# A change to a kernel

A Trainium2 kernel in raw Bass. Each change is traced through the code before it is run; then its result is given, and at the end why.

## The inputs

From the reference program:

~~~python
kernel_name = 'mk_macaron_d1_jaxref_r8_1a96ea'
~~~

The reference program's inputs, by name, type and shape:

~~~text
L0_attn_x: float32 [2, 1024, 128]
L0_attn_W_dkv: float32 [128, 32]
L0_attn_W_uk: float32 [32, 512]
L0_attn_W_uv: float32 [32, 512]
L0_attn_W_dq: float32 [128, 64]
L0_attn_W_uq: float32 [64, 512]
L0_attn_W_qr: float32 [64, 256]
L0_attn_W_kr: float32 [128, 32]
L0_attn_W_out: float32 [512, 128]
L0_attn_idx_wq: float32 [128, 256]
L0_attn_idx_wk: float32 [128, 64]
L0_attn_idx_w: float32 [4]
L0_attn_raw_delta: float32 [16]
L0_ffn_w_qkv: float32 [128, 384]
L0_ffn_w_o: float32 [128, 128]
L0_ffn_g1: float32 [128]
L0_ffn_b1: float32 [128]
L0_ffn_wg: float32 [128, 8]
L0_ffn_w1: float32 [8, 128, 512]
L0_ffn_bb1: float32 [8, 512]
L0_ffn_w2: float32 [8, 512, 128]
L0_ffn_bb2: float32 [8, 128]
L0_ffn_g2: float32 [128]
L0_ffn_b2: float32 [128]
~~~

## The kernel

This version passes the check below. Parts that the changes do not touch are left out, as marked.

~~~python
from contextlib import ExitStack
import numpy as np
import concourse.bass as bass
from concourse import mybir
F32 = mybir.dt.float32
BF16 = mybir.dt.bfloat16
F32R = mybir.dt.float32r
U32 = mybir.dt.uint32
F16 = mybir.dt.float16
ALU = mybir.AluOpType
ACT = mybir.ActivationFunctionType
AX_X = mybir.AxisListType.X
P = 128
B, L, D = 2, 1024, 128
TOK = B * L
NT = TOK // P
TB = L // P
BANK = 512
NG = TOK // BANK
H, HD = 16, 8
PAIRS = B * H // 2
# ... lines 22 to 33 left out
NH, DH, DC, DCQ, DR = 8, 64, 32, 64, 32
NIH = 4
LW, KTS = 64, 96
NSEL = KTS - LW
HALF = DR // 2
BT = 16
NB = B * L // BT
GB = BT // 4
PHASES = B * TB // 2
# ... lines 43 to 48 left out
ROWKV = 2 * DR + DC
ROWG = ROWKV + DC
SCALE2 = float((DH + DR) ** -0.5)
# ... lines 52 to 55 left out
def place(i):
    q, r = divmod(i, PER)
    far = (r // 2) % 2 == 0
    return q, far, (far_tile if far else near_tile)(q), 2 * (r // 4) + r % 2
# ... lines 60 to 65 left out
def onehots():
    units = []
    for i in range(NB):
        q, far, tile, k = place(i)
        if not far:
# ... lines 71 to 74 left out
def scores_of(s):
    return tile_of(s) % TB * P + LW
def index_units():
    units = []
    for q in range(PHASES):
        base = PER * (q - 1) - SHIFT
        for half in range(2):
            units += [(base - 5 + 2 * half + h // 2, 2 * q, half, h) for h in range(NIH)]
        units += [(base + 4 + h // 2, 2 * q + 1, 0, h) for h in range(NIH)]
# ... lines 84 to 96 left out
INDEX = index_units()
# ... lines 98 to 118 left out
    at, out = 0, []
# ... lines 120 to 131 left out
def constants():
    f = np.float32
    q, k = np.arange(P)[:, None], np.arange(P)[None, :]
    sel = LW + np.arange(NSEL)[None, :]
    override = sel > q
    sign = np.where(np.arange(P) % DR < HALF, -1.0, 1.0)[:, None]
# ... lines 138 to 147 left out
def block_masks():
    g, h, t = (a.reshape(-1, 1) for a in np.meshgrid(np.arange(BT // 4), np.arange(NH), np.arange(4), indexing="ij"))
    k, tok = np.arange(P)[None, :], 4 * g + t
    own = np.where(k // NSEL == t, 0.0, -NEG)
    valid = [(k >= 16 * r + tok + 1) & (k <= 16 * r + tok + LW) for r in range(4)] + [np.broadcast_to(k >= LW, (P, P))]
    return np.ascontiguousarray(np.concatenate([np.concatenate([np.where(v, 0.0, -NEG), own], 1) for v in valid], 1).astype(np.float32))
def rotations():
    theta = (1.0 / np.float32(10000.0) ** (np.float32(2.0) * np.arange(HALF, dtype=np.float32) / np.float32(DR))).astype(np.float32)
    th = np.tile(theta.astype(np.float64), P // HALF)[:, None]
    t = np.arange(L)
    sign = np.where(np.arange(P) % DR < HALF, -1.0, 1.0)[:, None]
    tabs = []
    for pos in (t, np.where(t < LW, t, 2 * t - (LW - 1))):
# ... lines 161 to 164 left out
    at, off = {}, 0
    for n, v in constants().items():
        at[n] = (off, v.shape[1])
        off += v.shape[1]
    return at, off
def build(nc, ins, const_ap, rot_ap, mask_ap, out):
    at, width = const_layout()
    ffn = {n[7:]: a for n, a in ins.items() if n.startswith("L0_ffn_")}
    attn = {n[8:]: a for n, a in ins.items() if n.startswith("L0_attn_")}
    q_rows = nc.dram_tensor("q_rows", (PAIRS, 2, PARTS, HD, L), F32, kind="Internal").ap()
    k_rows = nc.dram_tensor("k_rows", (PAIRS, 2, HD, PARTS, L), F32, kind="Internal").ap()
    zero_rows = nc.dram_tensor("zero_rows", (MAXROWS, L), F32, kind="Internal").ap()
    wt_rows = nc.dram_tensor("wt_rows", (E, TOK), F32, kind="Internal").ap()
    kv_rows = nc.dram_tensor("kv_rows", (B * L, ROWG), F32, kind="Internal").ap()
    idx_rows = nc.dram_tensor("idx_rows", (PHASES, P * NSEL), F16, kind="Internal").ap()
    with ExitStack() as ctx:
        def sb(name, shape, dt=F32):
            return ctx.enter_context(nc.sbuf_tensor(name, shape, dt))
        def sem(name):
            return ctx.enter_context(nc.semaphore(name))
# ... lines 185 to 213 left out
        WKV = sb("WKV", [P, 2 * DR + DC])
        WIQ = sb("WIQ", [P, NIH * DH])
        WIK = sb("WIK", [P, 2 * DH])
        WDQ = sb("WDQ", [P, DCQ])
        WQR = sb("WQR", [DCQ, NH * DR])
        AQ = sb("AQ", [DCQ, NH * DC])
        MO = sb("MO", [P, NH * DC // P, D])
        idx_w = sb("idx_w", [P, NIH])
        delta_col = sb("delta_col", [P, 6])
        RT = sb("RT", [P, NSEL])
        maskb = sb("maskb", [P, 5, 2 * P], BF16)
        sg, sgp, aw = (sb(n, [P, NIH]) for n in ("sg", "sgp", "aw"))
# ... lines 226 to 263 left out
        QB = [view("ffn", (L,), F32R) for i in range(RING)]
        KB = [view("ffn", (L,), F32R) for i in range(RING)]
# ... lines 266 to 277 left out
        QALL = view("sel", (NH, TOK))
        OA = QALL[0:DC]
        RAW = QALL.rearrange("p h t -> p (h t)")
        ROT = QALL[:, NH // 2:, L:]
        CQ = QALL[0:DCQ, NH // 2:NH // 2 + 2, 0:L]
        KL = view("sel", (B, LW + L))
# ... lines 284 to 286 left out
        QT = [view("sel", (L,)) for i in range(2)]
# ... lines 288 to 290 left out
        OAX = view("oax", (NH * DC // P, TOK))
# ... lines 292 to 295 left out
        SC = [view("sel", (L,)) for i in range(2)]
# ... lines 297 to 301 left out
        views["early"] = views["sel"] - 4 * GB * ROWG
        KVR = view("early", (NT, 2 * DR))
        T1 = view("early", (L,))
        KTR, KTB = (QALL[P // 2:, NH // 2 + 2 * i:NH // 2 + 2 * i + 2, 0:L] for i in range(2))
# ... lines 306 to 308 left out
        MU, QRD, QRL = ([t[:, i * L:(i + 1) * L] for i in range(2)] for t in (ATTf, HNf, XNf))
# ... lines 310 to 331 left out
        zeroed, zero_stored, cut_done = (sem(n) for n in ("zeroed", "zero_stored", "cut_done"))
        v_done, va_ready = sem("v_done"), sem("va_ready")
        rows_spilled = [sem(f"rows_spilled{b}") for b in range(B)]
        rows_loaded = [sem(f"rows_loaded{i}") for i in range(RING)]
        s1_done, max_done, top_ready, mb_ready, mt_done, mt_ready, maxrow_loaded = (sem(n) for n in ("s1_done", "max_done", "top_ready", "mb_ready", "mt_done", "mt_ready", "maxrow_loaded"))
        st_done, exp_done, pv_done, ot_ready, o_turned, att_done = (sem(n) for n in ("st_done", "exp_done", "pv_done", "ot_ready", "o_turned", "att_done"))
        o_done, gate_done, lg_ready, eg_ready, w8_ready = (sem(n) for n in ("o_done", "gate_done", "lg_ready", "eg_ready", "w8_ready"))
        w8_turned, wt_ready, b2_done, acc0_ready = (sem(n) for n in ("w8_turned", "wt_ready", "b2_done", "acc0_ready"))
        a_done, gelu_done, y_done, acc_done = (sem(n) for n in ("a_done", "gelu_done", "y_done", "acc_done"))
        xr1_ready, xr2_ready, split_done, hr2_done, sum_ready, sum_turned = (sem(n) for n in ("xr1_ready", "xr2_ready", "split_done", "hr2_done", "sum_ready", "sum_turned"))
        wt_stored = sem("wt_stored")
        wb_loaded = [sem(f"wb_loaded{i}") for i in range(2)]
        ew_loaded = [sem(f"ew_loaded{i}") for i in range(2)]
        x_ready = sem("x_ready")
        stored = sem("stored")
        raw_loaded, uqk_turned, uqk_ready, prep_done, prep_ready = (sem(n) for n in ("raw_loaded", "uqk_turned", "uqk_ready", "prep_done", "prep_ready"))
        delta_loaded, sig_ready, ang_ready, trig_ready = (sem(n) for n in ("delta_loaded", "sig_ready", "ang_ready", "trig_ready"))
        qi_done, qi_ready, ki_done, ki_ready = (sem(n) for n in ("qi_done", "qi_ready", "ki_done", "ki_ready"))
# ... lines 350 to 356 stand in the diff
        ix_done, ix_out, sc_used, far_ready, near_ready, idx_ready = (sem(n) for n in ("ix_done", "ix_out", "sc_used", "far_ready", "near_ready", "idx_ready"))
        idx_stored, oh_ready = sem("idx_stored"), sem("oh_ready")
        idxb_loaded = [sem(f"idxb_loaded{half}") for half in range(2)]
        gathered = [sem(f"gathered{i}") for i in range(GR)]
        gt_done, gts_ready, s_done, min_ready, pb_ready = (sem(n) for n in ("gt_done", "gts_ready", "s_done", "min_ready", "pb_ready"))
        inverse_ready, pn_ready = sem("inverse_ready"), sem("pn_ready")
        tp_done, pts_ready, ob_done, oa_ready = (sem(n) for n in ("tp_done", "pts_ready", "ob_done", "oa_ready"))
        oa_moved = [sem(f"oa_moved{b}") for b in range(B)]
        mix_done = sem("mix_done")
        EXP0, PV0, ATT0, GELU0, Y0, ACC0, MAX0, OTURN0, OT0 = S_RING, len(GROUPS), 2, 4, 2, 2, S_RING, 1, 1
        block = ctx.enter_context(nc.Block())
        w1_d, w2_d = ffn["w1"], ffn["w2"].rearrange("e (c p) d -> e p c d", p=P)
        def sp_rows(sp, c, it, buf):
            g = PAIRS * c
            if not isinstance(it, int) or c:
                sp.wait_ge(pv_done, PV0 + len(GROUPS) * (g + it - RING + 1))
            pair = slice(it, it + 1) if isinstance(it, int) else bass.ds(it, 1)
            for s in range(2):
                r = TILE * s
                q = q_rows[pair, s].rearrange("a r d t -> (a r d) t").unsqueeze(1).broadcast_to([PARTS * HD, PARTS, L])
                k = k_rows[pair, s].rearrange("a d r t -> (a d r) t").unsqueeze(0).broadcast_to([PARTS, PARTS * HD, L])
# ... lines 378 to 391 left out
        def sp_spill(sp, c, b):
            sp.wait_ge(low_done, 8 * c + 8 // B * (b + 1))
            pairs, t = slice(b * (PAIRS // B), (b + 1) * (PAIRS // B)), slice(b * L, (b + 1) * L)
# ... lines 395 to 442 left out
        def sp_sel_loads(sp):
            sp.wait_ge(w_loaded, 16 * 10)
            for dst, src in ((WKV[:, 0:DR], attn["W_kr"]), (WKV[:, DR:DR + HALF], attn["W_kr"][:, HALF:]),
                             (WKV[:, DR + HALF:2 * DR], attn["W_kr"][:, 0:HALF]), (WKV[:, 2 * DR:], attn["W_dkv"]),
# ... lines 447 to 451 left out
                sp.dma_start(delta_col[x * HALF:(x + 1) * HALF, 0:1], attn["raw_delta"].rearrange("(i a) -> i a", a=1)).then_inc(delta_loaded, 16)
            sp.dma_start(bb1[:, :, :], ffn["bb1"].rearrange("e (f p) -> p e f", p=P), allow_slow_non_contiguous=True).then_inc(bb1_loaded, 16)
        def sp_near(sp, q):
            sp.wait_ge(near_ready, q + 1)
            sp.dma_start(idx_rows[q:q + 1].rearrange("a (p k) -> p (a k)", k=NSEL), bidh[:, q % 2, :]).then_inc(idx_stored, 16)
            sp.wait_ge(idx_stored, 16 * (q + 1))
            if q == 0:
                sp.wait_ge(kt_c, 4)
            for half in range(2):
                if q:
                    sp.wait_ge(oh_ready, len([i for i, c in ONEHOTS if i < q * PER - PER // 2 * (1 - half)]))
                k = slice(half * 4 * BANK, (half + 1) * 4 * BANK)
                sp.dma_start(IDXB[:, k], idx_rows[q][k].partition_broadcast(P)).then_inc(idxb_loaded[half], 16)
        def sp_moved(sp, q):
            sp.wait_ge(oa_ready, 4 * (q + 1))
            for tile in (far_tile(q), near_tile(q)):
                t = slice(tile * P, (tile + 1) * P)
                for h in range(NH):
                    sp.dma_start(OAX[h % 4 * DC:(h % 4 + 1) * DC, h // 4, t], OA[:, h, t]).then_inc(oa_moved[q // 4], 16)
# ... lines 471 to 476 stand in the diff
                for h in range(4):
                    sp.dma_start(QALL[row:row + DC, 4 * g + h, b * L:(b + 1) * L], src[n % 2][h * DC:(h + 1) * DC, :]).then_inc(q_placed[n % 2], 16)
        def sp_sel(sp):
            sp.wait_ge(x_ready, 1)
            for dst, src in ((RAW[0:DCQ, 0:NH * DH], attn["W_uq"]), (RAW[0:DC, NH * DH:2 * NH * DH], attn["W_uk"]),
                             (RAW[0:DC, 2 * NH * DH:3 * NH * DH], attn["W_uv"])):
                sp.dma_start(dst, src).then_inc(raw_loaded, 16)
            sp.dma_start(WOUT, attn["W_out"].rearrange("(j p) d -> p j d", p=P)).then_inc(raw_loaded, 16)
            sp.dma_start(MASKF, mask_ap).then_inc(mask_loaded, 16)
            sp.dma_start(ROT, rot_ap).then_inc(rot_loaded, 16)
            sp_round(sp, 0)
            sp.wait_ge(kv_ready, 1)
            sp.wait_ge(padded, 1)
            for b in range(B):
                sp.dma_start(kv_rows[b * L:(b + 1) * L].rearrange("(t p) n -> p t n", p=P),
                             KVS[:, b * TB:(b + 1) * TB, :]).then_inc(kv_stored, 16)
            for b in range(B):
                t = b * TB
                sp.dma_start(KV64[0:LW, t + 1:t + TB, :], KVS[LW:P, t:t + TB - 1, 2 * DR:ROWKV]).then_inc(kv64_loaded, 16)
                sp.dma_start(KV64[LW:P, t:t + TB, :], KVS[0:LW, t:t + TB, 2 * DR:ROWKV]).then_inc(kv64_loaded, 16)
                sp.dma_start(KV64[0:LW, t, :], KVS[0:LW, t, 2 * DR:ROWKV]).then_inc(kv64_loaded, 16)
            sp_round(sp, 1)
            sp_near(sp, 0)
            for n in range(B, 2 * B):
# ... lines 501 to 514 left out
        def pool_rstd(pool, n):
            for k in range(2):
                h = slice(k * NT // 2, (k + 1) * NT // 2)
# ... lines 518 to 547 left out
        def pool_maxrows(pool, c, it):
# ... lines 549 to 556 left out
            pool.tensor_scalar(parts[0], rowmax[:, :, :], -1.0, None, ALU.mult)
            pool.tensor_scalar(maxrest[:, :, :], rowmax[:, :, :], -1.0, None, ALU.mult)
# ... lines 559 to 578 left out
            for u in range(HALFWAY, UNITS):
                pool_cut(pool, c, it, buf, u)
            if left >= 1:
                for u in range(HALFWAY):
                    pool_cut(pool, c, it + 1, (buf + 1) % RING, u)
            if left >= 2:
                pool_maxrows(pool, c, it + 2)
        def pool_sel(pool):
            pool_rstd(pool, 3)
            pool.wait_ge(x_ready, 1)
            pool.wait_ge(xn_ready, NG * 2)
            pool.memset(KVS[:, :, ROWKV:], 1.0)
            pool.drain()
            pool.memset(KL[0:P // 2, :, :], 0.0)
            pool.memset(KL[P // 2:, :, 0:LW], 0.0)
            pool.drain()
            pool.memset(RT[P // 2:, :], 1.0)
            pool.wait_ge(mask_loaded, 16)
            pool.drain()
# ... lines 598 to 603 stand in the diff
                    d = 8 * q + k
                    if d == 4:
                        pool.wait_ge(qr_ready, 2 * 2 * B)
                    if d >= GR:
                        pool.wait_ge(ob_done, position(d - GR) + 1)
                    if k == 0:
                        pool.wait_ge(idx_ready, 3 * (q + 1))
                        pool.wait_ge(ix_out, IX_AT[2 * q, None, None] + 1)
                    for g in range(GB):
# ... lines 613 to 618 stand in the diff
                for t in range(4):
                    m = pe.transpose(bank[g][:, t * P:(t + 1) * P], tile(4 * g + t), ident)
                m.then_inc(turned, 1)
        def pe_pass1(pe, c, it, buf, u, visit, slot):
            n = PAIRS * c + it
            if u == 0:
                pe.wait_ge(rows_loaded[buf], ROW_LOADS * (PAIRS // RING * c + visit + 1))
            at = 0
            for j, (qt, k0, blocks) in enumerate(PASS1[u]):
                for s in range(2):
                    r = slice(TILE * s, TILE * (s + 1))
                    q = QPLACE[qt]
                    m = pe.matmul(bank[2 * slot + s][:, at * P:(at + blocks) * P], QB[buf][r, q * P:(q + 1) * P],
                                  KB[buf][r, k0 * P:(k0 + blocks) * P], start=(j == 0), stop=True, skip_group_check=True)
                at += blocks
            if PASS1[u][0][0] == PASS1[u][0][1]:
                for h in range(2):
                    for s in range(2):
                        r, w = slice(TILE * s, TILE * (s + 1)), slice(TILE * (1 - h), TILE * (3 - h))
# ... lines 638 to 645 left out
        def pe_scores(pe, c, it, buf, u, left):
# ... lines 647 to 656 left out
            for j, (g, kc, p, at) in enumerate(places(u)):
                for s in range(2):
                    r = slice(TILE * s, TILE * (s + 1))
# ... lines 660 to 715 left out
        def pe_ffn(pe, c):
            n_turn = (0, 4)[c]
            pe_turn(pe, lambda t: XN[:, t, :], n_turn, xn_ready, NG * 2 * c)
            for n in range(8):
                b, k = n // 4, n % 4
                if k == 0:
                    pe.wait_ge(xt_ready, NG * n_turn + NG // B * (b + 1))
                if n >= 4:
                    pe.wait_ge(low_done, 8 * c + n - 3)
                x = XT[:, b * L:(b + 1) * L].rearrange("p (t q) -> p t q", q=P)
# ... lines 726 to 788 left out
        def run_steps(eng, step, c):
            per = PAIRS // B // RING
            for b in range(B):
                n = per - (b == B - 1)
                with eng.Fori(0, n) as i:
                    for k in range(RING):
                        step(eng, c, b, i * RING + b * (PAIRS // B) + k, k, PAIRS, i + b * per)
            for k in range(RING):
                step(eng, c, B - 1, PAIRS - RING + k, k, RING - 1 - k, B * per - 1)
# ... lines 798 to 819 left out
        def pe_sel(pe):
            pe.wait_ge(sel_w_loaded, 16 * 10)
            pe.wait_ge(raw_loaded, 16 * 4)
            for j in range(NH // 2):
                pe.transpose(bank[4][:, j * DCQ:(j + 1) * DCQ], RAW[0:DCQ, j * P:(j + 1) * P], ident[0:DCQ, 0:DCQ])
            for k in range(2):
                for j in range(NH // 2):
                    o = (k + 1) * NH * DH + j * P
# ... lines 828 to 830 left out
            for h in range(NH):
                r, j = slice((h % 2) * DH, (h % 2 + 1) * DH), h // 2
                pe.matmul(bank[6 + h % 2][0:DCQ, j * DC:(j + 1) * DC], UQT[r, j, :], UKT[r, j, :], start=True, stop=True)
            for h in range(NH):
                r, j = slice((h % 2) * DH, (h % 2 + 1) * DH), h // 2
                m = pe.matmul(bank[4][h % 4 * DC:(h % 4 + 1) * DC, h // 4 * D:(h // 4 + 1) * D], UVT[r, j, :], WOUT[r, j, :],
                              start=True, stop=True)
            m.then_inc(prep_done, 1)
            pe_turn(pe, lambda t: XN[:, t, :], 3, xn_ready, NG)
            pe.wait_ge(prep_ready, 3)
            pe.wait_ge(xt_ready, NG * 4)
            for n in range(4):
                pe.matmul(bank[4 + n][0:DCQ, :], WDQ[:, :], XT[:, n * BANK:(n + 1) * BANK], start=True, stop=True).then_inc(cq_done, 1)
            pe.wait_ge(cq_ready, 4)
            pe_raw_queries(pe, 0)
            for n in range(8):
                if n >= 4:
                    pe.wait_ge(qi_ready, n - 3)
                pe.matmul(bank[(0, 1, 4, 5)[n % 4]][:, :], WIQ[:, (n % 2) * P:(n % 2 + 1) * P], XT[:, (n // 2) * BANK:(n // 2 + 1) * BANK],
                          start=True, stop=True).then_inc(qi_done, 1)
            for n in range(4):
                pe.wait_ge(qi_ready, n + 5)
# ... lines 853 to 861 stand in the diff
                else:
                    pe.wait_ge(kv_c, q - 1)
                for t in range(4):
# ... lines 865 to 874 stand in the diff
                else:
                    pe.wait_ge(kt_c, n - 1)
                pe.matmul(bank[2 + n % 2][0:ROWKV, :], WKV[:, :], XT[:, n * BANK:(n + 1) * BANK], start=True, stop=True).then_inc(kt_done, 1)
            pe_index(pe, INDEX[IX_AT[0, None, None]])
            pe_swap(pe, 1)
            pe.wait_ge(kt_c, 4)
            pe_raw_queries(pe, 2)
            pe_raw_queries(pe, 3)
            pe_swap(pe, 2)
            pe_swap(pe, 3)
            for u in INDEX:
                if u[0] < 0 and u[1] == 2:
                    pe_index(pe, u)
            pe.wait_ge(qr_ready, 2 * 2 * B)
            pe.wait_ge(qt_ready, 2 * 2 * B)
            for i in range(2):
                pe.wait_ge(q_placed[i], 16 * 16 * B)
            pe.wait_ge(kv64_loaded, 16 * 3 * B)
            pe.wait_ge(kl_ready, 1)
# ... lines 894 to 909 left out
            for gq in range(NG):
                if gq % (NG // B) == 0:
                    pe.wait_ge(oa_moved[gq // (NG // B)], 16 * NH * TB)
                for t in range(4):
                    tile = 4 * gq + t
                    for x in range(NH * DC // P):
                        m = pe.matmul(bank[gq][:, t * P:(t + 1) * P], OAX[:, x, tile * P:(tile + 1) * P], MO[:, x, :],
                                      start=(x == 0), stop=(x == NH * DC // P - 1))
                m.then_inc(mix_done, 1)
        def pe_raw_queries(pe, n):
            g, b = n // B, n % B
            for half in range(2):
                blk = slice(half * BANK, (half + 1) * BANK)
                if n >= 3:
                    pe.wait_ge(qt_ready, 2 * (n - 1) + half + 1)
                pe.matmul(bank[2 + half][:, :], AQ[:, g * P:(g + 1) * P], CQ[:, b, blk], start=True, stop=True).then_inc(qt_done, 1)
                if n >= 1:
                    pe.wait_ge(mu_ready, 2 * (n - 1) + half + 1)
                pe.matmul(bank[6 + half][:, :], WQR[:, g * P:(g + 1) * P], CQ[:, b, blk], start=True, stop=True).then_inc(mu_done, 1)
        def pe_swap(pe, n):
            for half in range(2):
                if n >= 1:
                    pe.wait_ge(qr_ready, 2 * n)
                pe.wait_ge(mu_ready, 2 * n + half + 1)
                pe.matmul(bank[4 + half][:, :], cst("swap"), MU[n % 2][:, half * BANK:(half + 1) * BANK], start=True, stop=True)\
                  .then_inc(mus_done, 1)
        def pe_index(pe, unit):
# ... lines 937 to 947 left out
            r = slice((h % 2) * DH, (h % 2 + 1) * DH)
            lo, hi = half * BANK, min(scores_of(s), (half + 1) * BANK)
            pe.matmul(o[:, 0:hi - lo], QI[r, h // 2, tile * P:(tile + 1) * P], KI[r, b * L + lo:b * L + hi],
                      start=True, stop=True).then_inc(ix_done, 1)
        def pe_keys(pe, x):
            q, far, tile, k = place(x)
# ... lines 954 to 956 left out
            if far:
# ... lines 958 to 969 left out
        def pe_scored(pe, x):
            q, far, tile, k = place(x)
# ... lines 972 to 974 left out
            b, w0 = tile // TB, tile % TB * P + (LW if k >= 4 else 0)
            pe.wait_ge(qs_ready, x // 2 + 1)
            qs = QS[x // 2 % 2][:, x % 2 * P:(x % 2 + 1) * P]
            pe.matmul(o[:, 0:P], qs, KL[:, b, w0:w0 + P], start=True, stop=True)
# ... lines 979 to 984 left out
        def pe_turned(pe, x):
            q, far, tile, k = place(x)
# ... lines 987 to 991 left out
            if not far:
                for g in range(GB):
                    m = pe.transpose(bank[6][:, 2 * P + g * DC:2 * P + (g + 1) * DC],
                                     GTS[x % 3][2 * DR:ROWKV, g * P:(g + 1) * P], ident[2 * DR:ROWKV, 2 * DR:ROWKV])
            m.then_inc(tp_done, 1)
        def pe_mixed(pe, x):
            q, far, tile, k = place(x)
# ... lines 999 to 1004 left out
            pe.matmul(o, KVS[:, tile, 2 * DR:ROWKV] if k >= 4 else KV64[:, tile, :], pts[:, 0:P], start=True, stop=True)
            for g in range(GB):
                rows = G[(8 * q + k) % GR][:, g, 2 * DR:ROWKV] if far else pts[:, 2 * P + g * DC:2 * P + (g + 1) * DC]
# ... lines 1008 to 1048 left out
        def act_ffn(act, c):
            n_turn = (0, 4)[c]
            act_turn(act, n_turn)
            for n in range(8):
                act.wait_ge(qk_done, 8 * c + n + 1)
                b, k = n // 4, n % 4
                t = b * L + k % 2 * BANK
                act.activation((qparts, kparts)[k // 2][:, 0, t:t + BANK], bank[4 + k][:, :], ACT.Copy).then_inc(high_done, 1)
            for g in range(NG):
                act.wait_ge(v_done, NG * c + g + 1)
                b, t0 = 4 * g // TB, 4 * g % TB
                for t in range(4):
                    dst = VA[:, b * (PAIRS // B):(b + 1) * (PAIRS // B), :, t0 + t, 0:HD].rearrange("p a s d -> p (a s) d")
# ... lines 1062 to 1094 left out
        def act_log(act, tensors):
            act.drain()
            for t in tensors:
                act.activation(t, t, ACT.Exp, scale=-1.0)
            act.drain()
            for t in tensors:
                m = act.activation(t, t, ACT.Ln, bias=1.0)
            return m
        def act_sel(act):
            act.wait_ge(delta_loaded, 16 * 8)
            act.activation(delta_col[:, 1:2], delta_col[:, 0:1], ACT.Exp, scale=-1.0).then_inc(sig_ready, 1)
            act.wait_ge(uqk_turned, 1)
            act.activation(UQT.rearrange("p a b -> p (a b)"), bank[4][:, 0:NH // 2 * DCQ], ACT.Copy).then_inc(uqk_ready, 1)
            act.activation(UKT.rearrange("p a b -> p (a b)"), bank[5][:, 0:NH // 2 * DC], ACT.Copy).then_inc(uqk_ready, 1)
            act.activation(UVT.rearrange("p a b -> p (a b)"), bank[5][:, NH // 2 * DC:NH * DC], ACT.Copy).then_inc(uqk_ready, 1)
            act.wait_ge(prep_done, 1)
            for k in range(2):
                act.activation(AQ[:, :].rearrange("p (j s c) -> p s j c", s=2, c=DC)[:, k],
                               bank[6 + k][0:DCQ, 0:NH // 2 * DC].rearrange("p (j c) -> p j c", c=DC), ACT.Copy).then_inc(prep_ready, 1)
            act.activation(MO[:, :, :].rearrange("p a d -> p (a d)"), bank[4][:, 0:NH * DC // P * D], ACT.Copy).then_inc(prep_ready, 1)
            act.wait_ge(ang_ready, 1)
            act.activation(delta_col[:, 3:5], delta_col[:, 1:3], ACT.Sin).then_inc(trig_ready, 1)
            act_turn(act, 3)
            for n in range(4):
                act.wait_ge(cq_done, n + 1)
                act.activation(CQ[:, n // 2, (n % 2) * BANK:(n % 2 + 1) * BANK], bank[4 + n][0:DCQ, :], ACT.Copy).then_inc(cq_ready, 1)
            act_round(act, 0)
# ... lines 1122 to 1128 stand in the diff
            early = [u for u in INDEX if u[0] < 0 and u[1] < 2 and u[2] is not None]
            for u in early[0:NIH]:
                act_index(act, u)
            for q in range(4):
                act.wait_ge(kv_done, q + 1)
                src = bank[2 + q % 2][:, :].rearrange("p (t n) -> p t n", n=P)
                rows = slice(4 * q, 4 * q + 4)
# ... lines 1136 to 1146 stand in the diff
                act.activation(KTB[:, b, t:t + BANK], o[0:2 * DR, :], ACT.Abs)
                act.activation(KL[2 * DR:ROWKV, b, LW + t:LW + t + BANK], o[2 * DR:ROWKV, :], ACT.Copy)
                act.activation(KTR[:, b, t:t + BANK], o[0:2 * DR, :], ACT.Relu).then_inc(kt_c, 1)
            act_log(act, (KTB,)).then_inc(kt_log, 1)
            act_index(act, INDEX[IX_AT[0, None, None]])
            for n in range(B, 2 * B):
                act_round(act, n)
                act_log(act, (MU[n % 2],)).then_inc(mu_log, 1)
            for u in INDEX:
                if u[0] < 0 and u[1] == 2:
                    act_index(act, u)
            for i in range(2):
                act.wait_ge(q_placed[i], 16 * 16 * B)
            act_queries(act, 0)
            act_queries(act, 1)
            for x in range(2):
                act_weights(act, x)
            act_scaled(act, 0)
            for i in range(NB):
# ... lines 1166 to 1172 left out
                for u in INDEX:
                    if u[0] == i:
                        act_index(act, u)
        def act_round(act, n):
            if n >= 2:
                act.wait_ge(q_placed[n % 2], 16 * 16 * (n // 2))
            for half in range(2):
                act.wait_ge(qt_done, 2 * n + half + 1)
                act.activation(QT[n % 2][:, half * BANK:(half + 1) * BANK], bank[2 + half][:, :], ACT.Identity, scale=-SCALE2).then_inc(qt_ready, 1)
            if n >= 2:
                act.wait_ge(qr_ready, 2 * (n - 1))
            for half in range(2):
                act.wait_ge(mu_done, 2 * n + half + 1)
                act.activation(MU[n % 2][:, half * BANK:(half + 1) * BANK], bank[6 + half][:, :], ACT.Abs)
        def act_index(act, unit):
            _, s, half, h = unit
            v = IX_AT[s, half, h]
            act.wait_ge(ix_done, v + 1)
            o = bank[v % 2]
            if half is None:
                q = s // 2
                src = o[0:NSEL, 0:P].rearrange("p (g t) -> p t g", t=4)
                for t in range(4):
                    m = act.activation(IDX[t * NSEL:(t + 1) * NSEL, q, :], src[:, t, :], ACT.Copy)
                    m.then_inc(ix_out if t == 3 else idx_ready, 1)
                return
            n = min(scores_of(s), (half + 1) * BANK) - half * BANK
            r = SCORED.index(v)
            if r >= 4:
                act.wait_ge(sc_used, r - 3)
            m = act.activation(RL[r % 4][:, 0:n], o[:, 0:n], ACT.Relu, scale=aw[:, h:h + 1])
            if h == NIH - 1:
                act.drain()
                m = act.activation(RL[r % 4][:, 0:n], RL[r % 4][:, 0:n], ACT.Identity, scale=sg[:, h:h + 1])
            m.then_inc(ix_out, 1)
        def act_queries(act, j):
# ... lines 1209 to 1212 left out
            act.activation(QS[j % 2].rearrange("p (g h t) -> p g h t", h=NH, t=4),
                           QALL[:, :, t0:t0 + 2 * BT].rearrange("p h (g t) -> p g h t", t=4), ACT.Copy).then_inc(qs_ready, 1)
        def act_turned(act, x):
            far = place(x)[1]
# ... lines 1217 to 1219 left out
            n = 2 * P if far else 3 * P
# ... lines 1221 to 1230 left out
        def dve_norm(dve, src, dst, n, done):
            for k, h in enumerate(dve_sums(dve, src)):
                dve.wait_ge(rstd_ready, 2 * n + k + 1)
                for t in h:
                    m = dve.tensor_scalar(dst[:, t, :], src[:, t, :], mv[:, t, 0:1], rstd[:, t:t + 1], ALU.subtract, ALU.mult)
                    if done is not None and t % 4 == 3:
                        m.then_inc(done, 1)
        def dve_sums(dve, src):
            halves = [range(h * NT // 2, (h + 1) * NT // 2) for h in range(2)]
            for h in halves:
# ... lines 1241 to 1246 left out
                dve.tensor_scalar(vareps[:, h[0]:h[-1] + 1], mv[:, h[0]:h[-1] + 1, 1], FFN_EPS, None, ALU.add).then_inc(var_ready, 1)
# ... lines 1248 to 1275 left out
        def dve_outputs(dve, c, b, it):
# ... lines 1277 to 1281 left out
            att = ATT[:, :, :].rearrange("p t d -> p (t d)")[:, b * L:(b + 1) * L].rearrange("p (h t d) -> p h t d", h=2, d=D)
            for s in range(2):
                m = dve.tensor_tensor(att[:, :, :, bass.ds((it - b * TB) * (2 * HD) + s * HD, HD)], o[:, s, :, :, 0:HD],
                                      rsum[:, s, :, :].unsqueeze(3).broadcast_to([P, 2, 4, HD]), ALU.mult)
# ... lines 1286 to 1292 left out
        def dve_split(dve, c, e, buf, visit):
            dve.wait_ge(ew_loaded[buf], 32 * (E // 2 * c + 1 + visit))
            for w, parts in ((W1[buf], W1R[buf]), (W2[buf], W2R[buf])):
                dve.tensor_scalar(parts[0][...], w, 1.0, None, ALU.mult)
# ... lines 1297 to 1300 left out
        def dve_expert(dve, c, e, buf, visit, last):
            for tb in range(NG + 1):
# ... lines 1303 to 1308 left out
                if tb >= 1:
                    t, k = slice((tb - 1) * BANK, tb * BANK), (tb - 1) % 2
# ... lines 1311 to 1313 left out
                    dve.tensor_tensor(YW[k], bank[4 + k][:, :], WB[buf][:, t], ALU.mult).then_inc(acc_done, 1)
                    dve.drain()
                    m = dve.tensor_tensor(ACC[:, t], ACC[:, t], YW[k], ALU.add)
# ... lines 1317 to 1320 left out
        def dve_ffn(dve, c):
            ln = (0, 4)[c]
            dve_norm(dve, X, XN, ln, xn_ready)
            if c == 0:
# ... lines 1325 to 1330 left out
                dve.tensor_tensor(half_ident[:, TILE:2 * TILE], ident[:, 0:TILE], ident[:, TILE:], ALU.add)
                dve.tensor_copy(mask_steps[:, TILE:2 * TILE], cst("mask_qk")).then_inc(masks_ready, 1)
            for n in range(8):
                b, k = n // 4, n % 4
                t = slice(b * L + k % 2 * BANK, b * L + (k % 2 + 1) * BANK)
# ... lines 1336 to 1347 left out
            for gq in range(NG):
                dve.wait_ge(o_done, NG * c + gq + 1)
                dve.tensor_tensor(XN[:, 4 * gq:4 * gq + 4, :], XN[:, 4 * gq:4 * gq + 4, :],
                                  bank[4 + gq][:, :].rearrange("p (t d) -> p t d", d=D), ALU.add)
# ... lines 1352 to 1354 left out
            if c == 0:
                dve.tensor_scalar(gains[:, 2:, :], gains[:, 2:, :], 0.5, None, ALU.mult)
                dve.drain()
            for g in range(NG):
                t = slice(4 * g, 4 * g + 4)
                dve.tensor_tensor(X[:, t, :], X[:, t, :], gains[:, 3, :].unsqueeze(1).broadcast_to([P, 4, D]), ALU.add)
            for g in range(NG):
                t = slice(g * BANK, (g + 1) * BANK)
# ... lines 1363 to 1372 left out
            dve.tensor_reduce(g16[:, 1, :], lg[:, :, :], AX_X, ALU.add)
# ... lines 1374 to 1376 left out
            dve.tensor_tensor(pr[:, :, :], lg[:, :, :], per_tile(1), ALU.mult)
# ... lines 1378 to 1383 left out
            dve.tensor_tensor(g16[:, 2, :], top8[:, :, 0], top8[:, :, 1], ALU.add)
# ... lines 1385 to 1392 left out
            for k in range(2):
                dve.tensor_tensor(oh[:, k, :, :], oh[:, k, :, :], top8[:, :, k:k + 1].broadcast_to([P, NT, E]), ALU.mult)
            dve.drain()
            dve.tensor_tensor(oh[:, 0, :, :], oh[:, 0, :, :], oh[:, 1, :, :], ALU.add)
            dve.drain()
            dve.tensor_tensor(W8[:, :, :], oh[:, 0, :, :], per_tile(2), ALU.mult).then_inc(w8_ready, 1)
            dve.wait_ge(acc0_ready, NG * (c + 1))
            for k, op in ((0, ALU.mult), (1, ALU.add)):
# ... lines 1401 to 1406 left out
            for gq in range(NG):
                s = slice(4 * gq, 4 * gq + 4)
                dve.wait_ge(sum_turned, NG * c + gq + 1)
                dve.tensor_tensor(HN[:, s, :], HN[:, s, :], bank[gq][:, :].rearrange("p (t d) -> p t d", d=D), ALU.add)
            dve.drain()
            halves = dve_sums(dve, HN)
            for t in range(NT):
                dve.scalar_tensor_tensor(XN[:, t, :], HN[:, t, :], mv[:, t, 0:1], gains[:, 2, :], ALU.subtract, ALU.mult)
            for k, h in enumerate(halves):
                dve.wait_ge(rstd_ready, 2 * (ln + 2) + k + 1)
                dve.drain()
                for t in h:
                    m = dve.scalar_tensor_tensor(X[:, t, :], XN[:, t, :], rstd[:, t:t + 1], X[:, t, :], ALU.mult, ALU.add)
            m.then_inc(x_ready, 1)
            dve.drain()
        def dve_sel(dve):
            dve_norm(dve, X, XN, 3, xn_ready)
            dve.wait_ge(sel_w_loaded, 16 * 10)
            dve.tensor_scalar(sg[:, :], idx_w[:, :], 0.0, 2.0, ALU.is_ge, ALU.mult)
            dve.drain()
            dve.tensor_scalar(sg[:, :], sg[:, :], -1.0, None, ALU.add)
            dve.drain()
            dve.tensor_tensor(sgp[:, 0:NIH - 1], sg[:, 0:NIH - 1], sg[:, 1:NIH], ALU.mult)
            dve.tensor_tensor(aw[:, :], idx_w[:, :], sg[:, :], ALU.mult).then_inc(sg_ready, 1)
            dve.wait_ge(sig_ready, 1)
            dc = delta_col
            dve.tensor_scalar(dc[:, 2:3], dc[:, 1:2], 1.0, None, ALU.add)
            dve.drain()
            dve.reciprocal(dc[:, 5:6], dc[:, 2:3])
            dve.drain()
            dve.tensor_scalar(dc[:, 1:2], dc[:, 5:6], -2.0 * np.pi, np.pi, ALU.mult, ALU.add)
            dve.drain()
            dve.tensor_scalar(dc[:, 1:2], dc[:, 1:2], 3.1415925, -3.1415925, ALU.min, ALU.max)
            dve.tensor_scalar(dc[:, 2:3], dc[:, 5:6], -np.pi, None, ALU.mult).then_inc(ang_ready, 1)
            dve_rotations(dve)
            dve_magnitudes(dve, 0)
            for n in range(4):
                dve.wait_ge(ki_done, n + 1)
                dve.tensor_copy(KI[:, n * BANK:(n + 1) * BANK], bank[(0, 1, 4, 5)[n]][:, :]).then_inc(ki_ready, 1)
            dve_rotated(dve, 0)
# ... lines 1447 to 1462 stand in the diff
            for u in STEPS:
                if u[0] < 0 and u[1] == 2:
                    dve_select(dve, u)
            for i in range(2):
                dve.wait_ge(q_placed[i], 16 * 16 * B)
            for i in range(3):
                dve.memset(GTS[i][ROWKV:, :], 0.0)
            for b in range(B):
                dve.tensor_copy(TAB[0][:, 4 * b:4 * b + 4, :], KVS[:, TB * b:TB * b + 4, :])
            dve.drain()
            for b in range(B):
                dve.tensor_tensor(REST[:, 4 * b:4 * b + 4, :], KVS[:, TB * b:TB * b + 4, :], TAB[0][:, 4 * b:4 * b + 4, :], ALU.subtract)
            dve.drain()
            dve.tensor_copy(TAB[1], REST)
            dve.drain()
            dve.tensor_tensor(TAB[2], REST, TAB[1], ALU.subtract).then_inc(tab_ready, 1)
            dve.drain()
            for x in range(AHEAD):
                dve_onehot(dve, x)
# ... lines 1482 to 1488 left out
            for i in range(NB):
# ... lines 1490 to 1499 left out
                for u in STEPS:
                    if u[0] == i:
                        dve_select(dve, u)
            dve_attended(dve, NB // 4 - 1)
            for gq in range(NG):
                dve.wait_ge(mix_done, gq + 1)
                m = dve.tensor_tensor(X[:, 4 * gq:4 * gq + 4, :], X[:, 4 * gq:4 * gq + 4, :],
                                      bank[gq][:, :].rearrange("p (t d) -> p t d", d=D), ALU.add)
            m.then_inc(x_ready, 1)
            dve.drain()
        def dve_rotations(dve):
            dc = delta_col
            dve.wait_ge(trig_ready, 1)
            dve.tensor_tensor(dc[:, 0:1], dc[:, 4:5], dc[:, 4:5], ALU.mult)
            dve.tensor_scalar(dc[:, 1:2], dc[:, 3:4], -1.0, None, ALU.mult)
            dve.drain()
            dve.tensor_scalar(dc[:, 0:1], dc[:, 0:1], -2.0, 1.0, ALU.mult, ALU.add)
            dve.tensor_tensor(dc[:, 1:2], dc[:, 1:2], cst("sign"), ALU.mult)
            dve.drain()
            dve.tensor_scalar(dc[:, 2:3], dc[:, 1:2], -1.0, None, ALU.mult)
            dve.drain()
            dve.wait_ge(rot_loaded, 16)
            for k in range(2):
                co, si = ROT[:, 2 * k, :], ROT[:, 2 * k + 1, :]
                dve.tensor_scalar(QRD[0], si, dc[:, 2:3], None, ALU.mult)
                dve.tensor_scalar(T1, co, dc[:, 1:2], None, ALU.mult)
                dve.drain()
                dve.scalar_tensor_tensor(co, co, dc[:, 0:1], QRD[0], ALU.mult, ALU.add)
# ... lines 1528 to 1548 stand in the diff
                m = MU[n % 2][:, half * BANK:(half + 1) * BANK]
                dve.scalar_tensor_tensor(m, bank[6 + half][:, :], 0.0, m, ALU.max, ALU.add).then_inc(mu_ready, 1)
        def dve_rotated(dve, n):
            halves = [slice(half * BANK, (half + 1) * BANK) for half in range(2)]
            dve.drain()
            if n >= 2:
                dve.wait_ge(q_placed[n % 2], 16 * 16 * (n // 2))
            for k, dst in ((0, QRD[n % 2]), (1, QRL[n % 2])):
                dve.scalar_tensor_tensor(dst, MU[n % 2], -SCALE2, ROT[:, 2 * k, :], ALU.mult, ALU.mult)
                for half in range(2):
                    dve.wait_ge(mus_done, 2 * n + half + 1)
                    dve.scalar_tensor_tensor(T1[:, halves[half]], bank[4 + half][:, :], -SCALE2, ROT[:, 2 * k + 1, halves[half]],
                                             ALU.mult, ALU.mult)
                dve.drain()
                dve.tensor_tensor(dst, dst, T1, ALU.add).then_inc(qr_ready, 1)
                dve.drain()
        def dve_select(dve, unit):
            _, s, step = unit
            q, tile, w, sc = s // 2, tile_of(s), scores_of(s), SC[s % 2]
            dve.drain()
            if step in ("add0", "add1"):
# ... lines 1570 to 1572 left out
                for h in range(1, NIH):
# ... lines 1574 to 1577 left out
                    dve.scalar_tensor_tensor(o, RL[(r - 1) % 4][:, 0:n] if h == 1 else o,
                                             sgp[:, h - 1:h] if h < NIH - 1 else sg[:, h - 1:h], RL[r % 4][:, 0:n],
                                             ALU.mult, ALU.add).then_inc(sc_used, 2 if h == 1 else 1)
                return
            if step == "out":
                f = bidf[:, q % 2, :]
                if s % 2 == 0:
# ... lines 1585 to 1588 left out
                    dve.tensor_scalar(f, f, float(tile // TB * L), None, ALU.add).then_inc(far_ready, 1)
# ... lines 1590 to 1593 left out
                if tile % TB == 0:
                    dve.tensor_copy(near0[:, :], bidx[:, :])
                    dve.drain()
                    dve.tensor_tensor(near0[:, :], near0[:, :], cst("keep"), ALU.mult)
                    dve.drain()
                    dve.tensor_tensor(fh, near0[:, :], cst("fill"), ALU.add).then_inc(near_ready, 1)
# ... lines 1600 to 1602 left out
            r = slice(step // 3 * 8, step // 3 * 8 + 8)
# ... lines 1604 to 1613 left out
        def dve_onehot(dve, x):
            q, far, tile, k = place(x)
            if far:
# ... lines 1617 to 1623 left out
        def dve_keys(dve, x):
# ... lines 1625 to 1627 left out
            dve.tensor_tensor(GTS[x % 3][0:ROWKV].rearrange("p (t j) -> p t j", j=NSEL),
                              bank[4 + x % 2][0:ROWKV, :].rearrange("p (t j) -> p t j", j=NSEL),
                              RT[0:ROWKV, :].unsqueeze(1).broadcast_to([ROWKV, BT, NSEL]), ALU.mult).then_inc(gts_ready, 1)
# ... lines 1631 to 1638 left out
        def dve_attended(dve, j):
            dve.wait_ge(ob_done, 4 * j + 4)
            o = bank[7][j % 4 * DC:(j % 4 + 1) * DC, :]
            for pair in range(2):
                _, _, tile, k = place(4 * j + 2 * pair)
                t0 = tile * P + k * BT
                cols = slice(pair * 2 * P, (pair + 1) * 2 * P)
                m = dve.tensor_copy(OA[:, :, t0:t0 + 2 * BT].rearrange("p h (g t) -> p g h t", t=4),
                                    o[:, cols].rearrange("p (g h t) -> p g h t", h=NH, t=4))
# ... lines 1648 to 1707 left out
def kernel(**inputs):
# ... lines 1709 to 1719 left out
    out = nc.dram_tensor("out_x", (B, L, D), F32, kind="ExternalOutput").ap()
# ... lines 1721 to 1729 left out
~~~

## The check

Each version is built for the chip and then run in the instruction-level simulator with its race detector on. The run must end, and the outputs must be finite and agree with the reference within bounds. A version can fail by a data race, a semaphore race, a deadlock, NaN or inf, wrong values, a read of memory that it has not written, or a refusal by the build. The simulator fills memory that was never written with NaN and refuses most reads of bytes that still belong to an earlier tile. The race detector takes semaphore waits and drains, with what follows from them, as order. Queue order serves between TensorE's matmuls and transposes, except in the row-tile case below; on another engine it does not order a compute instruction's write after an earlier compute instruction's read, whatever the distance. It also counts as data races, when nothing orders them, two engines on one PSUM bank and 32-partition quadrant, reads included; two matmuls from different row tiles of one tiling mode into one bank and quadrant; and two Pool instructions in which different Q7 cores both read or both write the same 16 partitions, the cores being counted from each operand's start partition. A wait on an engine's compute instruction covers its earlier compute instructions. Most reads of SBUF or PSUM bytes last written under another tensor's name are refused, padding included.

## Change 1, to the kernel above

~~~diff
--- before.py
+++ after.py
@@ -350,7 +350,7 @@
         kv_done, kv_c, kv_log, kv_ready, kv_stored, kt_log = (sem(n) for n in ("kv_done", "kv_c", "kv_log", "kv_ready", "kv_stored", "kt_log"))
         mask_loaded, padded, kv64_loaded, tab_ready, sg_ready, qs_ready = (sem(n) for n in ("mask_loaded", "padded", "kv64_loaded", "tab_ready", "sg_ready", "qs_ready"))
         rot_loaded, cq_done, cq_ready = (sem(n) for n in ("rot_loaded", "cq_done", "cq_ready"))
-        kt_done, kt_c, kl_ready = (sem(n) for n in ("kt_done", "kt_c", "kl_ready"))
+        kt_done, kt_c, kl_ready, rot_ready = (sem(n) for n in ("kt_done", "kt_c", "kl_ready", "rot_ready"))
         qt_done, qt_ready, mu_done, mu_log, mu_ready = (sem(n) for n in ("qt_done", "qt_ready", "mu_done", "mu_log", "mu_ready"))
         mus_done, qr_ready = sem("mus_done"), sem("qr_ready")
         q_placed = [sem(f"q_placed{i}") for i in range(2)]
@@ -471,6 +471,7 @@
         def sp_round(sp, n):
             g, b = n // B, n % B
             if n >= B:
+                sp.wait_ge(kl_ready, 1)
                 sp.wait_ge(qr_ready, 2 * (n + 1))
             for src, row, ready in ((QT, 2 * DR, qt_ready), (QRD, 0, qr_ready), (QRD, DR, qr_ready), (QRL, 3 * DR, qr_ready)):
                 sp.wait_ge(ready, 2 * (n + 1))
@@ -598,6 +599,7 @@
             pool.tensor_copy(maskb[:, :, :].rearrange("p v n -> p (v n)"), MASKF)
             pool.drain()
             pool.memset(spare[:, 10:11], 0.0).then_inc(padded, 1)
+            pool_local_keys(pool)
             pool.wait_ge(kv_stored, 16 * B)
             for q in range(PHASES):
                 for k in range(8):
@@ -613,6 +615,22 @@
                         pool.indirect_dma_start(G[d % GR][:, g, :], None, kv_rows,
                                                 bass.IndirectOffsetOnAxis(ap=IDX[:, q, k * GB + g:k * GB + g + 1], axis=0))\
                             .then_inc(gathered[d % GR], 16)
+        def pool_local_keys(pool):
+            lo, mid = P // 2, P // 2 + DR
+            pool.wait_ge(kt_log, 1)
+            pool.wait_ge(rot_ready, 1)
+            for b in range(B):
+                pool.tensor_tensor(KTB[:, b, :], KTB[:, b, :], KTR[:, b, :], ALU.add)
+            pool.drain()
+            for b in range(B):
+                up, down, far = QALL[lo:mid, NH // 2 + 2 + b, 0:L], QALL[mid:, NH // 2 + 2 + b, 0:L], QALL[lo:mid, NH // 2 + b, 0:L]
+                pool.tensor_tensor(up, up, ROT[lo:mid, 0, :], ALU.mult)
+                pool.tensor_tensor(far, down, ROT[mid:, 1, :], ALU.mult)
+            pool.drain()
+            for b in range(B):
+                up, far = QALL[lo:mid, NH // 2 + 2 + b, 0:L], QALL[lo:mid, NH // 2 + b, 0:L]
+                m = pool.tensor_tensor(KL[ROWKV:, b, LW:], up, far, ALU.add)
+            m.then_inc(kl_ready, 1)
         def pe_turn(pe, tile, n, ready, base):
             for g in range(NG):
                 pe.wait_ge(ready, base + g + 1)
@@ -853,9 +871,9 @@
                 pe.matmul(bank[(0, 1, 4, 5)[n]][:, :], WIK[:, :], XT[:, n * BANK:(n + 1) * BANK], start=True, stop=True).then_inc(ki_done, 1)
             pe.wait_ge(ki_ready, 4)
             early = [u for u in INDEX if u[0] < 0 and u[1] < 2 and u[2] is not None]
+            pe_swap(pe, 0)
             for u in early[0:NIH]:
                 pe_index(pe, u)
-            pe_swap(pe, 0)
             for q in range(4):
                 if q < 2:
                     pe.wait_ge(qt_ready, q + 1)
@@ -865,10 +883,10 @@
                     m = pe.matmul(bank[2 + q % 2][:, t * P:t * P + ROWKV], XT[:, (4 * q + t) * P:(4 * q + t + 1) * P], WKV[:, :],
                                   start=True, stop=True)
                 m.then_inc(kv_done, 1)
+            pe.wait_ge(kv_c, 4)
+            pe_raw_queries(pe, 1)
             for u in early[NIH:]:
                 pe_index(pe, u)
-            pe.wait_ge(kv_c, 4)
-            pe_raw_queries(pe, 1)
             for n in range(4):
                 if n < 2:
                     pe.wait_ge(qt_ready, 2 + n + 1)
@@ -1122,7 +1140,7 @@
             for n in range(8):
                 act.wait_ge(qi_done, n + 1)
                 act.activation(QI[:, n % 2, (n // 2) * BANK:(n // 2 + 1) * BANK], bank[(0, 1, 4, 5)[n % 4]][:, :], ACT.Copy).then_inc(qi_ready, 1)
-                if n == 3:
+                if n == 1:
                     act_log(act, (MU[0],)).then_inc(mu_log, 1)
             act.wait_ge(sg_ready, 1)
             act.wait_ge(padded, 1)
@@ -1136,11 +1154,13 @@
                 act.activation(KVS[:, rows, 0:2 * DR], src[:, :, 0:2 * DR], ACT.Abs)
                 act.activation(KVS[:, rows, 2 * DR:ROWKV], src[:, :, 2 * DR:ROWKV], ACT.Copy)
                 act.activation(KVR[:, rows, :], src[:, :, 0:2 * DR], ACT.Relu).then_inc(kv_c, 1)
+            act_round(act, 1)
+            for u in early[NIH:2 * NIH]:
+                act_index(act, u)
             act_log(act, (KVS[:, :, 0:2 * DR],)).then_inc(kv_log, 1)
-            for u in early[NIH:]:
+            act_log(act, (MU[1],)).then_inc(mu_log, 1)
+            for u in early[2 * NIH:]:
                 act_index(act, u)
-            act_round(act, 1)
-            act_log(act, (MU[1],)).then_inc(mu_log, 1)
             for n in range(4):
                 act.wait_ge(kt_done, n + 1)
                 o, b, t = bank[2 + n % 2], n // 2, (n % 2) * BANK
@@ -1447,16 +1467,17 @@
             early = [[u for u in STEPS if u[0] < 0 and u[1] == s] for s in range(2)]
             for u in early[0][0:2]:
                 dve_select(dve, u)
+            for u in early[0][2:8]:
+                dve_select(dve, u)
             dve.wait_ge(kv_log, 1)
             dve.tensor_tensor(KVS[:, :, 0:2 * DR], KVS[:, :, 0:2 * DR], KVR, ALU.add).then_inc(kv_ready, 1)
-            for u in early[0][2:]:
+            for u in early[0][8:]:
                 dve_select(dve, u)
             dve_magnitudes(dve, 1)
             dve_select(dve, early[1][0])
             dve_rotated(dve, 1)
             for u in early[1][1:]:
                 dve_select(dve, u)
-            dve_local_keys(dve)
             for n in range(B, 2 * B):
                 dve_magnitudes(dve, n)
                 dve_rotated(dve, n)
@@ -1528,21 +1549,7 @@
                 dve.scalar_tensor_tensor(si, si, dc[:, 0:1], T1, ALU.mult, ALU.add)
                 dve.drain()
             dve.tensor_copy(RT[0:DR, :], ROT[0:DR, 0, LW:KTS])
-            dve.tensor_copy(RT[DR:2 * DR, :], ROT[DR:2 * DR, 1, LW:KTS])
-        def dve_local_keys(dve):
-            lo, mid = P // 2, P // 2 + DR
-            for n in range(4):
-                b, t = n // 2, slice((n % 2) * BANK, (n % 2 + 1) * BANK)
-                dve.wait_ge(kt_log, 1)
-                m = KTB[:, b, t]
-                dve.tensor_tensor(m, m, KTR[:, b, t], ALU.add)
-                dve.drain()
-                dve.tensor_tensor(T1[lo:mid, 0:BANK], QALL[lo:mid, NH // 2 + 2 + b, t], ROT[lo:mid, 0, t], ALU.mult)
-                dve.tensor_tensor(T1[lo:mid, BANK:], QALL[mid:, NH // 2 + 2 + b, t], ROT[mid:, 1, t], ALU.mult)
-                dve.drain()
-                m = dve.tensor_tensor(KL[ROWKV:, b, LW + (n % 2) * BANK:LW + (n % 2 + 1) * BANK], T1[lo:mid, 0:BANK], T1[lo:mid, BANK:], ALU.add)
-                dve.drain()
-            m.then_inc(kl_ready, 1)
+            dve.tensor_copy(RT[DR:2 * DR, :], ROT[DR:2 * DR, 1, LW:KTS]).then_inc(rot_ready, 1)
         def dve_magnitudes(dve, n):
             dve.wait_ge(mu_log, n + 1)
             for half in range(2):
~~~

### Trace

1. Hunks in order.
   - Semaphores: `rot_ready` is new.
   - `sp_round`: `kl_ready` wait for n >= 2.
   - `pool_sel`: calls `pool_local_keys` after the `padded` increment and before the `kv_stored` wait.
   - `pool_local_keys`: new, on KTB, KTR, ROT and KL[96:], incrementing `kl_ready`.
   - PE: `pe_swap(pe, 0)` (banks 4, 5) moves before the first four index units; `pe_raw_queries(pe, 1)` (banks 2, 3, 6, 7) moves before `early[NIH:]`.
   - ACT: log of MU[0] after n == 1; `act_round(act, 1)` and index units 4..7 go before the KVS log, and the MU[1] log before units 8 on.
   - DVE: six select steps move before the `kv_log` wait; `dve_local_keys` is removed; the last RT copy increments `rot_ready`.

2. Geometry. NH = 8, DR = 32, L = 1024. KTR = QALL[64:128, 4:6, 0:L] and KTB = QALL[64:128, 6:8, 0:L]. `up` is QALL[64:96, 6+b], `down` QALL[96:128, 6+b], `far` QALL[64:96, 4+b], which is KTR space. ROT is QALL[:, 4:, L:], so its columns never meet these. ROWKV = 96, so the output is KL[96:128, b, 64:], 32 partitions by 1024. All shapes agree, and everything is in SBUF, which GpSimd can reach.

3. Arithmetic. Old: KTB += KTR, then T1 halves = up*ROT[64:96, 0] and down*ROT[96:, 1], then their sum into KL. New: the same three stages over whole rows, with `up` in place and `far` replacing T1. KTR is dead once added, and `pool.drain()` separates that read from the `far` write. In the second stage `up` writes 64..95 while `down` reads 96..127, so there is no overlap. The second drain orders `up` and `far` before the final add. The values are unchanged.

4. Do Pool cores collide? The Trainium skill's GPSIMD page says consecutive Pool instructions are not a barrier between cores. Counting cores from each operand's start: stage one starts at 64, so core 2 takes 96..111. In stage two, `down` starting at 96 gives 96..111 to core 0, but the drain lies between. Within stage two, `up` uses cores 0, 1 on 64..95; the other instruction reads 96..127 and writes 64..95 with cores 0, 1. Each 16-partition group keeps one core per direction, for b = 0 and b = 1. In stage three, core 0 reads 64..79 and writes 96..111; no other write to 96 starts elsewhere without a drain.

5. The neighbour before: `pool.memset(spare[:, 10:11], 0.0).then_inc(padded, 1)` writes 64..79 with core 4, and the first add writes 64..79 with core 0. No drain stands between them. However, ACT executes `act.wait_ge(padded, 1)` before its early index units, and `kt_log` comes later on ACT. `pool.wait_ge(kt_log, 1)` therefore implies the memset completed. The neighbour after is `kv_stored`, then indirect DMAs into G, which do not touch KL; `pool.wait_ge(ob_done, ...)` later follows PE's `kl_ready` wait.

6. Are the inputs ready? ACT writes KTB and KTR for n = 0..3, then `act_log(act, (KTB,)).then_inc(kt_log, 1)`, which covers the earlier ACT writes. ROT is finished by DVE with a drain after each k; `rot_ready` on the last RT copy covers those. Everything is reached under the name of QALL or its views.

7. Who overwrites these bytes? `sp_round` for n = 2 writes heads 4..7, columns 0:L, all row blocks: KTR and KTB. n = 3 writes columns L:, which is ROT. Formerly DVE order with `qr_ready` protected them; now `sp.wait_ge(kl_ready, 1)` does. n = 0, 1 write heads 0..3 only. DVE's rotations for n = 1, 2, 3 merely read ROT alongside Pool.

8. Waits lost with the removed DVE block: only `kt_log`. Next on DVE is `dve_magnitudes(dve, 2)`, waiting `mu_log` 3, incremented by ACT after `kt_log`. The later GTS memsets wait `q_placed`, hence SP's `kl_ready` wait. PE's `pe.wait_ge(kl_ready, 1)` now follows Pool, and its ACT rows KL[64:96] are covered by `kt_c` 4.

9. PE order and banks. `pe_swap(0)` writes banks 4, 5 after `ki_ready` 4, so DVE has read the KI results, and `qi_ready` 5..8 was waited. It waits `mu_ready` 1, 2, which DVE issues before its KI copies. `pe_raw_queries(1)` follows `kv_c` 4, so ACT has left banks 2, 3; banks 6, 7 are guarded by `mu_ready` 1, 2. `kt` n = 0, 1 wait `qt_ready` 3, 4 and n = 2, 3 wait `kt_c` 1, 2. Index units stay in banks 0, 1 in unchanged relative order; their bank waits are in left-out lines.

10. Deadlock on ACT? After `kv_c` 4, `act_round(1)` waits `qt_done` 3, 4 and `mu_done` 3, 4; PE issues these straight after `kv_c` 4, before units 4 on. Units 4..7 have r = 4..7 (taking the printed half order) and wait `sc_used` 1..4. DVE's add of units 0..3 gives 2+1+1 = 4. It follows `dve_rotated(0)`, needing `mus_done` 2 from the swap already issued.

11. DVE's moved steps need units 4..7, which ACT now issues before `kv_log`, so `early[0][2:8]` cannot block `kv_log`. Units 8..11 wait `sc_used` 5..8 from the second add of s = 0, which precedes `dve_magnitudes(1)`. That one waits `mu_log` 2, set before unit 8 on ACT. `dve_rotated(1)` waits `mus_done` 4, after the kt loop and index unit of phase 0; ACT reaches both without it.

12. Could Pool block the chain? `kt_log` needs `kt_done`, `kt_c`, index units and DVE selects. None printed waits on a gather or on `kl_ready`. SP's rounds 2 and 3 wait `kl_ready`, after storing kv and running `sp_near(0)`. Gathers start later only.

13. ACT hazards: each `act_log` opens with a drain and drains between Exp and Ln, so MU[0] after n == 1, KVS and MU[1] are ordered after their Abs writes. QT[1] and MU[1] are written earlier than before; the exact layout of "sel" views is partly left out, though the printed ones are allocated separately.

14. Semaphore races: `rot_ready` and `kl_ready` each have one increment from one engine; the `mu_log` and `qt_ready` sequences keep their order.

15. Weighing: no fault emerges. The riskiest access is Pool's rewrite and reading of QALL rows 64..127 against SP's later placement, closed by `sp.wait_ge(kl_ready, 1)`. Next is the core overlap with the `spare` memset, closed through `padded` and `kt_log`. What remains is left-out waits. The forecast is a pass.

Verdict before the run: it passes the check (chance of passing: 82 in 100).

### Result

The version failed with a data race.

~~~text
RaceCondition: Serialization hazard (Pool instruction with Q7 core 0 reading SBUF partitions 64-79 then Pool instruction with Q7 core 4 reading SBUF partitions 64-79): the earlier instruction is Pool instruction #264 and engine Pool is only synchronized with Pool instructions through #262 when the current instruction issues; two Q7 cores both reading, or both writing, the same 16 SBUF partitions at the same time can corrupt data and hang the Pool engine (seen on trn2 hardware). Make the Pool engine wait for the earlier instruction's completion before it issues the current one.
Earlier instruction:
I-1435 :  PL TensorTensor out=[dt.float32@arena_set+3568768:[[36992, 32], [1, 1024]]] in=[dt.float32@arena_set+2381824:[[36992, 32], [1, 1024]], dt.float32@arena_set+2377728:[[36992, 32], [1, 1024]]] op=AluOpType.add  update:S[kl_ready]++1
Current instruction:
I-1441 :  PL DMACopy out=[dt.float32@arena_set+33408:[[36992, 128], [1, 128]]] in=[dt.float32@kv_rows_set:[[128, 2048], [1, 128]], dt.uint32@IDX_set:[[256, 128], [1, 1]], R[Pool_last_index_1439]] queue=qPoolDynamic mode=Copy oob_is_err=True cce_op=AluOpType.bypass single_packet=False ant_dge_precooked=False  update:S[gathered0]+=16
~~~

## Trying a fix

The earlier instruction, Pool #264, is the last `m = pool.tensor_tensor(KL[ROWKV:, b, LW:], up, far, ALU.add)`: it carries the `kl_ready` increment. Its inputs start at partition 64, so core 0 reads 64-79. The current one, I-1441, is the first gather into `G`; its `IDX` operand spans 128 partitions from 0, so core 4 reads 64-79. Pool is synchronized only through #262, before the final adds. `pool.wait_ge(kv_stored, 16 * B)` counts SP's stores, which do not depend on those adds. The added call `pool_local_keys(pool)` puts the adds directly before the gathers; step 5 considered only bytes of KL and `G`. The repair must complete the adds before any gather. A drain at the helper's end covers both; the entry is already ordered through `padded` and `kt_log`.

~~~diff
--- before.py
+++ after.py
@@ -632,4 +632,5 @@
                 m = pool.tensor_tensor(KL[ROWKV:, b, LW:], up, far, ALU.add)
             m.then_inc(kl_ready, 1)
+            pool.drain()
         def pe_turn(pe, tile, n, ready, base):
             for g in range(NG):
~~~

The drain completes both final adds before the gathers issue, so core 0's reads of partitions 64-79 end before core 4 reads `IDX` there. It waits only for Pool's own earlier work, and `kl_ready` still rises once when its add completes, so no count and no cycle is added. The remaining risk is a later fault hidden by the first, chiefly around the reordered PE, ACT and DVE work or waits in left-out lines; a pass is likely. Chance of passing: 83 in 100.

The patched version passed the check.

The pass confirms that the drain closes the reported pair and that no second fault lay behind it in the check; the patched version was not run on a chip. It cures the fault, since the final adds are complete before the first gather issues. It gives up only the overlap of those adds with the gathers' issue, and every part of the change stays. A `pool.wait_ge(kl_ready, 1)` before the first gather would order the same pair, since a wait on the last add covers the one before it; that form was not run.

## Why change 1 failed

Two Pool instructions in which different Q7 cores both read, or both write, the same 16 partitions need a completion wait or a drain between them, and an indirect DMA's index operand counts as such a read. That rule comes from the stated check and the message, which says that the hazard was seen on trn2 hardware. Before the change DVE did these adds; the only Pool compute after the last drain was the `spare` memset, covered by `padded`, on which SP waits before its `kv_stored` DMAs.

The trace in hindsight. Step 5 went wrong: "The neighbour after is `kv_stored`, then indirect DMAs into G, which do not touch KL". It looked at the gather's destination and the adds' output, and left out the index operand `ap=IDX[:, q, k * GB + g:k * GB + g + 1]`. The step had just compared cores for the `spare` memset, and the same comparison for the gather would have shown the overlap.

Step 4 counted cores within `pool_local_keys` and stopped at its last stage, although it had core 0 reading 64..79 there. Step 12's "Gathers start later only" holds for the deadlock that it argues, but it is issue order alone and does not keep the gather's index read behind the adds. Step 5's closing of the memset pair through `padded` and `kt_log` holds. Step 15 inherited the gap when it named the riskiest access.

To carry over. When compute is added to the Pool queue, count the Q7 cores of its instructions that no drain or wait yet covers against those of the later Pool instructions, including an indirect DMA's index operand. Where different cores both read or both write the same 16 partitions, require a drain, or a wait that implies the earlier instruction's completion.
